# A change to a kernel

A Trainium2 kernel in Tile. Each change is traced through the code before it is run; then its result is given, and at the end why.

## The inputs

The reference program's inputs, by name, type and shape:

~~~text
x: float32 [16, 1024, 64]
adj: int32 [1024, 1024]
L0_gnn_W: float32 [64, 64]
L0_gnn_a: float32 [128, 1]
L1_gnn_w0: float32 [1, 1]
L1_gnn_b0: float32 [1]
L1_gnn_wa: float32 [64]
L1_gnn_ba: float32 [64]
L2_gnn_W: float32 [64, 64]
L2_gnn_a: float32 [128, 1]
L3_gnn_Wh: float32 [4, 64, 64]
L3_gnn_bh: float32 [4, 64]
L3_gnn_Wo: float32 [64, 256]
L3_gnn_bo: float32 [64]
L3_gnn_gamma: float32 [64]
L3_gnn_beta: float32 [64]
~~~

## The kernel

This version passes the check below. Parts that the changes do not touch are left out, as marked.

~~~python
from contextlib import ExitStack
import concourse.bass as bass
import concourse.tile as tile
from concourse import bass_isa, mybir
from concourse.masks import make_identity
from concourse._compat import with_exitstack
F32 = mybir.dt.float32
F32R = mybir.dt.float32r
BF16 = mybir.dt.bfloat16
I32 = mybir.dt.int32
AF = mybir.ActivationFunctionType
ALU = mybir.AluOpType
AX = mybir.AxisListType
P = 128
FLT_MAX = 3.4028234e38
LN_EPS = 1e-5
ALPHA = 0.2
# ... lines 18 to 46 left out
):
    nc = tc.nc
    B, N, D = x.shape
    C = N // P
    H = L3_Wh.shape[0]
    HD = H * D
    NP = HD // P
    GB = 4
    NG = B // GB
    HALF = N // 2
    CH = C // 2
    const = ctx.enter_context(tc.tile_pool(name="const", bufs=1))
    xpool = ctx.enter_context(tc.tile_pool(name="x", bufs=1))
    small = ctx.enter_context(tc.tile_pool(name="small", bufs=4))
    ep = ctx.enter_context(tc.tile_pool(name="ep", bufs=2))
    ps_s = ctx.enter_context(tc.tile_pool(name="ps_s", bufs=2, space=bass.MemoryType.PSUM))
# ... lines 63 to 85 left out
        pt = ps_t.tile([P, HALF], F32, tag="t", name="wt")
# ... lines 87 to 107 left out
    def normalized(y, dst, n, sq):
        st = small.tile([P, n], F32, tag="ln_sum", name="ln_sum")
# ... lines 110 to 118 left out
        rstd = small.tile([P, n], F32, tag="ln_rstd", name="ln_rstd")
# ... lines 120 to 124 left out
        pt = ps_s.tile([P, N], F32, tag="s", name=f"pxT_{b}")
# ... lines 126 to 130 left out
    waiting = []
    def behind(step):
        waiting.append(step)
# ... lines 134 to 158 left out
    def gat_layer(pool, b, w, w2, masks, name):
# ... lines 160 to 177 left out
        total = small.tile([P, C], F32, tag="total", name=f"total_{name}_{b}")
        held = {}
# ... lines 180 to 191 left out
        def finish(o):
            rt = small.tile([P, C], F32, tag="rt", name="rt")
# ... lines 194 to 210 left out
    with tc.tile_pool(name="gT", bufs=1) as gtp:
        gT = gtp.tile([P, C, N], F32, tag="gT", name="gT")
        with tc.tile_pool(name="l0m", bufs=1) as l0m, tc.tile_pool(name="stage", bufs=2) as stage, tc.tile_pool(
# ... lines 214 to 256 left out
        GD = GB * D
        with tc.tile_pool(name="l1", bufs=1) as l1:
            for g in range(NG):
# ... lines 260 to 283 left out
                top = l1.tile([P, GD], F32, tag="top", name=f"top{g}", bufs=2)
                nc.vector.tensor_reduce(top, s.rearrange("p c f -> p f c"), AX.X, ALU.max)
                gtop = l1.tile([P, GD], F32, tag="gtop", name=f"gtop{g}", bufs=2)
# ... lines 287 to 330 left out
    with tc.tile_pool(name="l2", bufs=2) as l2:
# ... lines 332 to 353 left out
    def heads(b):
# ... lines 355 to 375 left out
        held = {}
        def scores(n, ic):
# ... lines 378 to 386 left out
            if ic % CH == 0:
                held["total", n, ic // CH] = small.tile([P, CH, 2], F32, tag="total2", name="total2")
            total = held["total", n, ic // CH]
# ... lines 390 to 404 left out
        def finish(n, q, o, total):
            rt = small.tile([P, CH, 2], F32, tag="rt2", name="rt2")
# ... lines 407 to 419 left out
    def head_out(b):
# ... lines 421 to 450 left out
        total = small.tile([P, C], F32, tag="total", name=f"total3_{b}")
        held = {}
        def scores(ic):
            s = ps_s.tile([P, N], F32, tag="s", name="s")
            for h in range(2):
                cols = slice(h * HALF, (h + 1) * HALF)
# ... lines 457 to 460 left out
            row_exp(l3, s, masks[ic], e, total[:, ic : ic + 1])
# ... lines 462 to 468 left out
        def finish(o):
            rt = small.tile([P, C], F32, tag="rt", name="rt")
            nc.vector.reciprocal(rt, total)
            v = ep.tile([P, C, D], F32, tag="v", name="v")
            nc.vector.tensor_tensor(v, o, bc_last(rt, D), ALU.mult)
            nc.vector.tensor_tensor(v, v, bc_mid(bo, C), ALU.add)
            leaky(v, v)
            m = ep.tile([P, C, D], F32, tag="m", name="m")
            res = ep.tile([P, C, D], F32, tag="res", name="res")
# ... lines 478 to 515 left out
):
    nc = tc.nc
    B, N, D = x.shape
    C = N // P
    H = L3_Wh.shape[0]
    HD = H * D
    NP = HD // P
    GB = 4
    NG = B // GB
    HALF = N // 2
    CH = C // 2
    const = ctx.enter_context(tc.tile_pool(name="const", bufs=1))
    xpool = ctx.enter_context(tc.tile_pool(name="x", bufs=1))
    small = ctx.enter_context(tc.tile_pool(name="small", bufs=4))
    ep = ctx.enter_context(tc.tile_pool(name="ep", bufs=2))
# ... lines 531 to 534 left out
    for g in range(NG):
        t = xpool.tile([P, C, GB, D], F32, tag=f"x{g}", name=f"x{g}")
        xg.append(t)
    def xb(b):
        return xg[b // GB][:, :, b % GB, :]
    def x_pair(b, c):
        return xg[b // GB][:, c, b % GB : b % GB + 2, :].rearrange("p b d -> p (b d)")
# ... lines 542 to 546 left out
    ident16 = const.tile([P, P], BF16, tag="ident16", name="ident16")
    nc.vector.tensor_copy(ident16, ident)
# ... lines 549 to 552 left out
    most_var = const.tile([P, GB * C], F32, tag="most_var", name="most_var")
# ... lines 554 to 561 left out
        pt = ps_t.tile([P, HALF], F32, tag="t", name="wt")
# ... lines 563 to 595 left out
    def normalizing(y, sq, late):
        n, t = y.shape[1], {}
        def mean():
            st = small.tile([P, n], F32, tag="ln_sum", name="ln_sum")
            nc.vector.tensor_reduce(st, y, AX.X, ALU.add)
            t["mean"] = small.tile([P, n], F32, tag="ln_mean", name="ln_mean")
            nc.vector.tensor_scalar(t["mean"], st, 1.0 / D, None, ALU.mult)
# ... lines 603 to 605 left out
        def scale():
            vs = small.tile([P, n], F32, tag="ln_vs", name="ln_vs")
            nc.vector.tensor_reduce(vs, sq, AX.X, ALU.add)
            ve = small.tile([P, n], F32, tag="ln_ve", name="ln_ve")
            nc.vector.tensor_scalar(ve, vs, 1.0 / D, LN_EPS, ALU.mult, ALU.add)
            rstd = small.tile([P, n], F32, tag="ln_rstd", name="ln_rstd")
            if late:
                nc.gpsimd.tensor_tensor(rstd, ve, neg_half, ALU.pow)
                return rstd
            root, step = inverse_root(rstd, ve)
            def first():
                root()
                soon.append(step)
            roots.append(first)
            return rstd
        return mean, centre, scale
    def moments(st):
        n = st.shape[1]
        t = {k: small.tile([P, n], F32, tag=f"bn_{k}", name=f"bn_{k}") for k in ("mean", "d", "var", "rstd", "shift")}
        v = nc.vector
        v.tensor_tensor(t["d"], st[:, :, 1], st[:, :, 4], ALU.subtract)
        v.tensor_tensor(t["var"], st[:, :, 2], st[:, :, 5], ALU.add)
        v.tensor_tensor(t["mean"], st[:, :, 1], st[:, :, 4], ALU.add)
        v.scalar_tensor_tensor(t["d"], t["d"], 0.25, t["d"], ALU.mult, ALU.mult)
        v.tensor_scalar(t["var"], t["var"], 1.0 / D, LN_EPS, ALU.mult, ALU.add)
        v.tensor_tensor(t["var"], t["var"], t["d"], ALU.add)
        root, step = inverse_root(t["rstd"], t["var"])
        def finish():
            step()
            v.scalar_tensor_tensor(t["shift"], t["mean"], -0.5, t["rstd"], ALU.mult, ALU.mult)
            return t["rstd"], t["shift"]
        return root, finish
    def scaled(dst, src, moments, rows):
        rstd, shift = moments
        for c in rows:
            nc.scalar.activation(
                dst[:, c, :], src[:, c, :], AF.Identity,
                bias=shift[:, c : c + 1], scale=rstd[:, c : c + 1],
            )
    def leaky(dst, v):
        nc.vector.scalar_tensor_tensor(dst, v, ALPHA, v, ALU.mult, ALU.max)
    waiting = []
    def behind(step, lag):
        waiting.append(step)
# ... lines 650 to 654 left out
    aT = const.tile([P, C, N], BF16, tag="aT", name="aT")
    adj_low = const.tile([P, C], F32, tag="adj_low", name="adj_low")
    adj_v = adj.rearrange("(p c) n -> c p n", c=C)
    def load_adj(stage):
        tiles = []
        for c in range(C):
            tiles.append(stage.tile([P, N], I32, tag="adj", name=f"adj{c}", bufs=C))
            nc.sync.dma_start(tiles[c], adj_v[c])
        return tiles
    def adjacency(stage, a_sb, c, copy):
# ... lines 665 to 668 left out
        def turn():
# ... lines 670 to 672 left out
            for k in range(C):
                nc.tensor.transpose(h["p"][:, k, :], gr_v[:, k, :], ident16)
        def back():
            copy(aT[:, :, c * P : (c + 1) * P], h["p"])
# ... lines 677 to 681 left out
    def gat_weights(W, a, name, zero_mean, queue):
# ... lines 683 to 685 left out
        ind = const.tile([P, 2 if zero_mean else 4], F32, tag=f"{name}_ind", name=f"{name}_ind")
        s12 = const.tile([P, B // 2, C, 4], F32, tag=f"{name}_s", name=f"{name}_s")
        sums = const.tile([P, B, C], F32, tag=f"{name}_sums", name=f"{name}_sums")
        checks.append((s12, sums))
# ... lines 690 to 693 left out
        return dict(wd=wd, w1=w1, w4=w4, ind=ind, s12=s12, sums=sums, a=a_sb)
    def gat_setup(w, name, zero_mean):
# ... lines 696 to 700 left out
        def scores():
# ... lines 702 to 708 left out
            for i in range(2):
                rows = slice(i * D, (i + 1) * D)
                nc.vector.tensor_copy(w4[rows, i : i + 1], wa[rows, 0:1])
                nc.vector.tensor_copy(w4[rows, 2 + i : 3 + i], wa[rows, 1:2])
        def rows():
            for r in range(4):
                rows = slice(r * 32, (r + 1) * 32)
# ... lines 716 to 718 left out
        def others():
            h["less"] = const.tile([P, P], F32, tag=f"{name}_less", name=f"{name}_less")
            nc.vector.tensor_copy(h["less"], ident)
            for i in range(2):
                rows = slice(i * D, (i + 1) * D)
                end = (i + 1) * D - 1
                nc.vector.tensor_scalar(
                    h["less"][rows, rows], ident[rows, rows], ident[rows, end : end + 1], None, ALU.subtract
                )
                nc.vector.tensor_copy(ind[rows, i : i + 1], ident[rows, end : end + 1])
        def project():
# ... lines 730 to 733 left out
            for i in range(2):
                rows = slice(i * D, (i + 1) * D)
# ... lines 736 to 738 left out
        if not zero_mean:
# ... lines 740 to 742 left out
    def gat_layer(w, name, zero_mean, own, room=None):
        w1, w4, ind, s12, sums, w_out = (w[k] for k in ("w1", "w4", "ind", "s12", "sums", "out"))
        F = D - 1 if zero_mean else D
        xT, G, pgs, pq, vals, only, stats = {}, {}, {}, {}, {}, {}, {}
        if not zero_mean:
            ring = [gp.tile([P, C, 32], F32, tag=f"only{r}", name=f"only{r}", bufs=1) for r in range(4)]
            for t in ring:
                nc.gpsimd.memset(t, 0.0)
        def prep_x(b, h):
            if h == 0:
                if room and b == 0:
                    xT[b] = room["xT"]()
                else:
                    t = gp.tile([P, N], F32, tag="xT", name=f"xT_{name}_{b}")
                    xT[b] = [t[:, i * HALF : (i + 1) * HALF] for i in range(2)]
            pt = ps_t.tile([P, CH, P], F32, tag="t", name="pxT")
            for j in range(CH):
                nc.tensor.transpose(pt[:, j, :], x_pair(b, h * CH + j), ident)
            nc.scalar.copy(xT[b][h], pt.rearrange("p j q -> p (j q)"))
        def prep_s(b, chunks):
            if 0 in chunks:
                pq[b] = ps_t.tile([P, HALF], F32, tag="t", name="ps12")
            for c in chunks:
                nc.tensor.matmul(
                    pq[b][:, 4 * c : 4 * c + 4], xT[b][c // CH][:, c % CH * P : (c % CH + 1) * P], w4,
                    start=True, stop=True,
                )
# ... lines 770 to 787 stand in the diff
            q = small.tile([P, C, 2], F32, tag="q", name="q")
            nc.scalar.activation(q, s2, AF.Exp, bias=up, scale=ALPHA - 1.0)
            pq[b] = (p, q, up)
        def scores_G(b, h):
            if (b, h) == (0, 1) and not zero_mean:
                parts = [ps_a.tile([P, HALF], F32, tag="acc", name="pg") for _ in range(2)]
                pgs[b, h] = parts
            else:
                pg = room["g"]() if room and b == 0 else ps_g.tile([P, 2, HALF], F32, tag="g", name="pg")
                parts = [pg[:, i, :] for i in range(2)]
                pgs[b, h] = [pg]
            for i in range(2):
                rows = slice(i * D, (i + 1) * D)
                nc.tensor.matmul(parts[i], w1[rows, :], xT[b][h][rows, :], start=True, stop=True)
        def exps_G(b, h):
            if h == 0:
                G[b] = gp.tile([P, 2, N], F32, tag="G", name=f"G_{name}_{b}")
            cols = slice(h * HALF, (h + 1) * HALF)
            parts = pgs[b, h]
            for i, part in enumerate(parts):
                dst = G[b][:, :, cols] if len(parts) == 1 else G[b][:, i, cols]
                nc.scalar.activation(dst, part, AF.Exp, bias=pq[b][2], scale=1.0 - ALPHA)
        def prep_G(b, h):
            scores_G(b, h)
            exps_G(b, h)
        def prep_v(b):
            p = pq[b - b % 2][0][:, :, b % 2]
            v = gp.tile([P, C, D], F32, tag="vals", name=f"vals_{name}_{b}", bufs=3)
            for c in range(C):
                nc.scalar.activation(v[:, c, :F], xb(b)[:, c, :F], AF.Copy, scale=p[:, c : c + 1])
            if zero_mean:
                nc.scalar.copy(v[:, :, F], p)
            else:
                only[b] = ring[b % 4]
                nc.scalar.copy(only[b][:, :, b % 2], p)
            vals[b] = v
# ... lines 824 to 829 stand in the diff
                e = gp.tile([P, N], F32, tag="e", name="e", bufs=7 if zero_mean else 10)
                nc.vector.scalar_tensor_tensor(
                    e, G[b - b % 2][:, b % 2, :], pq[b - b % 2][1][:, k, b % 2 : b % 2 + 1], aT[:, k, :],
                    ALU.max, ALU.mult,
                )
                return e
            def product(k, e):
                if k == 0:
                    held["y"] = ps_a.tile([P, HALF], F32, tag="acc", name=f"y_{name}_{b}")
                    if begins and not zero_mean:
                        pair["t"] = ps_u.tile([P, HALF], F32, tag="u", name=f"u_{name}_{b}")
# ... lines 841 to 845 left out
                if zero_mean:
                    return
                held[k] = e
                for kk in range(k - 3, k + 1) if k % 4 == 3 else ():
                    ee = held.pop(kk)
                    for h in range(2):
                        r = kk % 2 * 2 + h
                        nc.tensor.matmul(
                            pair["t"][r * 32 : (r + 1) * 32, :], only[b][:, kk, :],
                            ee[:, h * HALF : (h + 1) * HALF], start=begins and kk < 2, stop=closes and kk >= C - 2,
                        )
            def evict():
                y = ep.tile([P, HALF], F32, tag="y", name=f"yT_{name}_{b}")
                nc.scalar.copy(y, held["y"])
                held["s"] = y
                if closes and not zero_mean:
                    t = gp.tile([P, HALF], F32, tag="ysum", name=f"ysum_{name}_{b}")
                    nc.scalar.copy(t, pair["t"])
                    pair["ysum"] = t
            def project():
                y = held["s"]
                if zero_mean:
# ... lines 868 to 876 left out
                if begins:
                    n = 4 if joint else 2
                    at = 0 if joint else b % 2 * 2
                    tot = pos[0][:, CH * D : CH * D + n * CH].rearrange("p (j f) -> p j f", f=n)
                    for j in range(CH):
                        nc.tensor.matmul(
                            tot[:, j, :], pair["ysum"][:, j * P : (j + 1) * P], ind[:, at : at + n],
                            start=True, stop=True,
                        )
                    pair["tot"] = tot
                for j in range(CH):
                    for h, po in enumerate(pos):
                        rows = slice(h * D, (h + 1) * D)
# ... lines 890 to 894 left out
            def divide():
                pos, tot = held["p"]
                held["v"] = ep.tile([P, C, D], F32, tag="v", name="v")
                if not zero_mean:
                    if begins:
                        n = 2 if joint else 1
                        total = sums[:, b : b + n, :]
                        nc.vector.tensor_scalar(
                            total.rearrange("p u (h j) -> p u h j", h=2),
                            pair["tot"].rearrange("p j (u h) -> p u h j", h=2), 1e-30, None, ALU.max,
                        )
                        pair["r"] = small.tile([P, n, C], F32, tag="rt0", name="rt")
                        nc.vector.reciprocal(pair["r"], total)
# ... lines 908 to 917 stand in the diff
                for h, po in enumerate(pos):
                    if zero_mean:
                        for j in range(CH):
                            c = h * CH + j
                            nc.scalar.activation(
                                held["v"][:, c, :], po[:, j // 2, j % 2, :], AF.Copy, scale=rt[:, c : c + 1]
                            )
                        continue
                    nc.vector.tensor_tensor(
                        held["v"][:, h * CH : (h + 1) * CH, :].rearrange("p (t c) d -> p t c d", t=2), po,
                        rt[:, h * CH : (h + 1) * CH].rearrange("p (t c) -> p t c", t=2).unsqueeze(3).to_broadcast(
# ... lines 929 to 957 stand in the diff
                    return
                scaled(xb(b), held["m"], (rstd, shift), range(C))
            ends = [evict, project, divide, residual, norm, root, shift, store]
            if zero_mean:
                ends.insert(3, quotients)
            return unit, product, ends
        slots = {}
        def at(t, k, task):
            slots.setdefault((t, k), []).append(task)
        work = [attention(b) for b in range(B)]
        if zero_mean:
            ends = [(1, 1), (1, 3), (1, 4), (1, 5), (2, 0), (2, 1)]
            ends = [*ends, (2, 1), (2, 1), (4, 0)], [*ends, (2, 3), (2, 5), (3, 4)]
        else:
            ends = (
                [(1, 3), (1, 5), (1, 7), (2, 0), (2, 1), (2, 1), (2, 1), (4, 0)],
                [(1, 3), (1, 7), (2, 1), (2, 2), (2, 3), (2, 5), (2, 7), (3, 4)],
            )
        for b in range(B):
# ... lines 977 to 982 stand in the diff
                places = [(1, 0), (1, 1), (1, 1), (1, 1), *places[4:]]
            for task, (t, k) in zip(work[b][2], places):
                at(b + t, k, task)
        ahead = []
        for b in range(0, B, 2):
            halves = (range(CH), range(CH, C)) if zero_mean else (range(C), ())
            chain = [
                lambda b=b: prep_x(b, 0), lambda b=b: prep_x(b, 1), *(lambda b=b, c=c: prep_s(b, c) for c in halves),
                lambda b=b: prep_top(b), lambda b=b: prep_p(b), lambda b=b: prep_G(b, 0),
                lambda b=b: prep_G(b, 1), lambda b=b: prep_v(b), lambda b=b: prep_v(b + 1),
            ]
            if zero_mean:
                places = (-2, 0), (-2, 1), (-2, 5), (-2, 6), (-2, 7), (-1, 1), (-1, 4), (-1, 6), (-1, 2), (0, 4)
            else:
                places = (-3, 3), (-3, 3), (-3, 7), (-3, 7), (-2, 1), (-2, 3), (-2, 7), (-1, 3), (-1, 4), (0, 4)
            if b == 0 and not zero_mean:
# ... lines 999 to 1002 left out
            if b == 2 and not zero_mean:
                places = (-2, 4), (-2, 5), (-2, 6), (-2, 6), (-2, 6), (-2, 7), (-1, 1), *places[7:]
            for task, (t, k) in zip(chain, places):
# ... lines 1006 to 1009 left out
                else:
                    ahead.append(task)
        if room:
            ahead[-3:-1] = [lambda f=f, h=h: f(0, h) for f in (scores_G, exps_G) for h in range(2)]
        def go(extra, opening=()):
            for (t, k), todo in extra.items():
                for task in todo:
                    at(t, k, task)
            with tc.manual_schedule(engines=in_order):
                for task in opening:
                    task()
                for t in range(B + 1):
                    for k in range(C):
                        catch_up()
                        if t < B:
                            unit, product, _ = work[t]
                            e = unit(k)
                            behind(lambda product=product, k=k, e=e: product(k, e), LAG if zero_mean else 2 * LAG)
                        elif t == B and k == 0:
                            drain()
                        if t < B or (t == B and k < own):
                            for task in slots.get((t, k), []):
                                task()
            return [
                task for t in range(B, B + 3) for k in range(C) for task in slots.get((t, k), []) if (t, k) >= (B, own)
# ... lines 1035 to 1040 left out
    sums = const.tile([P, B, H + 1, C], F32, tag="sums", name="sums")
    bo, gamma, beta = (const.tile([P, D], F32, tag=k, name=k) for k in ("bo", "gamma", "beta"))
    def layer3_weights(pool):
# ... lines 1044 to 1071 left out
        def project():
# ... lines 1073 to 1075 left out
            for n in range(NP):
                for i in range(2):
                    rows = slice(i * D, (i + 1) * D)
# ... lines 1079 to 1082 left out
    def nodes_adj(c):
        a_sb = l3.tile([P, N], I32, tag="e", name=f"adj3_{c}", bufs=11)
        nc.sync.dma_start(a_sb, adj_v[c])
        def convert():
# ... lines 1087 to 1090 left out
            own = aN[:, c, c * P : (c + 1) * P]
            nc.vector.tensor_tensor(own, own, ident16, ALU.max)
        return convert
    xT2, hTs, shifts, vals, zs, zTs = {}, {}, {}, {}, {}, {}
    def shift_of(key, sq):
# ... lines 1096 to 1101 left out
        top = small.tile([P, 1], F32, tag="top", name="top")
        nc.vector.tensor_reduce(top, pn[:, : 2 * n], AX.X, ALU.max)
        gtop = small.tile([P, 1], F32, tag="gtop", name="gtop")
        nc.gpsimd.partition_all_reduce(gtop, top, P, bass_isa.ReduceOp.max)
        sh = small.tile([P, 1], F32, tag="shift", name="shift", bufs=6)
        shifts[key] = sh
        def below():
            nc.scalar.activation(sh, gtop, AF.Identity, bias=headroom, scale=-1.0)
        soon.append(below)
    def prep_x(b):
# ... lines 1112 to 1115 left out
        for h, pt in enumerate(pts):
            nc.scalar.copy(xT2[b][:, h * HALF : (h + 1) * HALF], pt)
    def prep_v(b):
        v = l3a.tile([P, C, D], F32, tag="vals", name=f"vals_{b}")
        nc.scalar.copy(v[:, :, : D - 1], xb(b)[:, :, : D - 1])
        nc.vector.memset(v[:, :, D - 1 : D], 1.0)
        vals[b] = v
    def prep_h(b, n, h):
        pts = two_banks("phT")
        cols = slice(h * HALF, (h + 1) * HALF)
        for i, pt in enumerate(pts):
            rows = slice(i * D, (i + 1) * D)
# ... lines 1128 to 1130 left out
        for i, pt in enumerate(pts):
# ... lines 1132 to 1136 left out
            nc.scalar.copy(hTs[b + i, n][0][:, cols], pt)
    def prep_sq(b, n, h):
        cols = slice(h * HALF, (h + 1) * HALF)
# ... lines 1140 to 1142 left out
    def heads(b, n):
        held = {}
        def scores(k, h):
            s = ps_s.tile([P, 2, HALF], F32, tag="s", name="s")
            hT = hTs[b, n][0]
            cols = slice(h * HALF, (h + 1) * HALF)
            for i in range(2):
                rows = slice(i * D, (i + 1) * D)
# ... lines 1151 to 1156 left out
        def mask(k, h, e):
            nc.vector.tensor_tensor(e, e, bc_mid(aT[:, k, h * HALF : (h + 1) * HALF], 2), ALU.mult)
            return e
        def product(k, h, e):
# ... lines 1161 to 1167 left out
            if k == C - 1:
                if h == 0:
                    held["y"] = l3.tile([P, 2, HALF], F32, tag="y", name=f"yT_{b}_{n}", bufs=1)
                nc.scalar.copy(held["y"][:, h, :], held[h])
                if h and not late:
                    rows = dram.tile([2, N], F32, tag="rows", name=f"rows_{b}_{n}")
# ... lines 1174 to 1178 left out
                    nc.sync.dma_start(
                        sums[:, b, 2 * n : 2 * n + 2, :], rows.rearrange("i (p j) -> p i j", j=C)
                    )
        def project_T():
# ... lines 1183 to 1185 left out
            part = [slice(i * D, (i + 1) * D) for i in range(2)]
# ... lines 1187 to 1191 left out
            for h in range(2):
                for i in range(2):
                    nc.scalar.copy(zTs[b][part[i], n, h * HALF : (h + 1) * HALF], pt[part[h], i, :])
        def inverse():
            rt = small.tile([P, 2, C], F32, tag="rt3", name="rt3")
            nc.vector.reciprocal(rt, sums[:, b, 2 * n : 2 * n + 2, :])
            rows = dram.tile([2, N], F32, tag="inverse", name=f"inverse_{b}_{n}")
            nc.sync.dma_start(rows.rearrange("i (p j) -> p i j", j=C), rt)
# ... lines 1200 to 1206 left out
        def project(q):
# ... lines 1208 to 1215 left out
            total = sums[:, b, 2 * n : 2 * n + 2, q * CH : (q + 1) * CH]
            nc.vector.tensor_copy(total.rearrange("p i (t c) -> p t c i", t=2), o[:, :, :, P : P + 2])
            rt = small.tile([P, 2, CH], F32, tag="rt3", name="rt3")
            nc.vector.reciprocal(rt, total)
            v = l3.tile([P, CH, P], F32, tag="v3", name="v3", bufs=1)
            for i in range(2):
                cols = slice(i * D, (i + 1) * D)
                nc.vector.tensor_tensor(
                    v[:, :, cols].rearrange("p (t c) d -> p t c d", t=2), o[:, :, :, cols],
                    rt[:, i].rearrange("p (t c) -> p t c", t=2).unsqueeze(3).to_broadcast([P, 2, 2, D]), ALU.mult,
# ... lines 1226 to 1236 left out
    def prep_out(b):
        def z_T():
            pt = ps_s.tile([P, C, P], F32, tag="s", name="pzT")
            for h in range(2):
                part = slice(h * CH, (h + 1) * CH)
                for c in range(h * CH, (h + 1) * CH):
                    nc.tensor.transpose(pt[:, c, :], zs[b][:, c, :], ident)
                nc.scalar.copy(
                    zTs[b][:, NP - 1, h * HALF : (h + 1) * HALF], pt[:, part].rearrange("p c q -> p (c q)")
                )
        held = {}
# ... lines 1248 to 1255 left out
        def h_2T(first=0):
# ... lines 1257 to 1262 left out
            if b == B - 1:
                nc.scalar.activation(sq, pt, AF.Square)
                nc.scalar.copy(hT[:, 0, :], pt)
                return
            nc.scalar.copy(hT[:, 0, :], pt)
# ... lines 1268 to 1273 left out
        def h_2v():
# ... lines 1275 to 1278 left out
            nc.scalar.copy(v, pt)
# ... lines 1280 to 1284 left out
    def head_out(b):
        held = {}
        def scores(k):
            s = ps_s.tile([P, 2, HALF], F32, tag="s", name="s")
            hT = hTs[b][0]
            for i in range(2):
                rows = slice(i * D, (i + 1) * D)
# ... lines 1292 to 1344 left out
        def gather():
            v = turned()
            rt = small.tile([P, C], F32, tag="rt4", name="rt4")
# ... lines 1348 to 1355 left out
        def last_quotient():
            total = sums[:, b, H, :]
# ... lines 1358 to 1362 left out
            nc.vector.tensor_copy(total.rearrange("p (h j) -> p j h", h=2), held["tot"])
            rt = small.tile([P, C], F32, tag="rt4", name="rt4")
# ... lines 1365 to 1368 left out
        def statistics(src):
            st = small.tile([P, C, 6], F32, tag="bn2", name="bn2", bufs=2)
            for c in range(C):
                nc.vector.bn_stats(st[:, c, :], src[:, c, :])
            d, var, mean, rstd = (
# ... lines 1374 to 1383 left out
        def last_norms():
            v, m = held["v"], held["m"]
            mean, rstd = statistics(v)
# ... lines 1387 to 1392 left out
            mean, rstd = statistics(v)
# ... lines 1394 to 1408 left out
            nc.vector.tensor_tensor(m, v, bc_last(held["rstd"], D), ALU.mult)
# ... lines 1410 to 1421 left out
        def stats_of(src, key):
            st = small.tile([P, C, 6], F32, tag="bn2", name="bn2", bufs=2)
# ... lines 1424 to 1426 left out
            if b < B - 2:
                roots.append(held["root"])
        def layer_stats():
# ... lines 1430 to 1432 left out
            held["m"] = ep.tile([P, C, D], F32, tag="m", name="m", bufs=4)
# ... lines 1434 to 1450 left out
        def shifted():
            mean, rstd = held["n2"]
            shift = small.tile([P, C], F32, tag="ln_ve", name="ln_shift")
            nc.vector.scalar_tensor_tensor(shift, mean, -1.0, rstd, ALU.mult, ALU.mult)
            held["n2"] = rstd, shift
        def step_2():
            held["n2"] = held["n2"]()
        def rows_2():
            res = ep.tile([P, C, D], F32, tag="m", name="res", bufs=4)
            scaled(res, held["m"], held["n2"], range(C))
            nc.sync.dma_start(out[b].rearrange("(p c) d -> p c d", c=C), res)
        def finish():
            res = ep.tile([P, C, D], F32, tag="m", name="res", bufs=4)
            nc.vector.tensor_tensor(res, held["m"], bc_last(held["rstd"], D), ALU.mult)
# ... lines 1465 to 1485 left out
    def layer1_scales():
# ... lines 1487 to 1491 left out
        for k, n in (("c0", D**0.5), ("b0", 1.0), ("wa", None)):
            size = small.tile([P, 1], F32, tag="size", name="size")
            nc.vector.scalar_tensor_tensor(size, l1[k], -1.0, l1[k], ALU.mult, ALU.max)
            if n:
                nc.vector.scalar_tensor_tensor(spread, size, n, spread, ALU.mult, ALU.add)
            else:
                nc.vector.tensor_tensor(spread, spread, size, ALU.mult)
        l1["spread"] = spread
    his, los = {}, {}
    def prep_l1(g, q):
        h = {}
        x = xg[g][:, :, 2 * q : 2 * q + 2, :].rearrange("p c b d -> p c (b d)")
        def size():
# ... lines 1505 to 1519 left out
        def exponents():
            wa, ba, t, pf = l1["wa"], l1["ba"], h["t"], h["pf"]
            top = small.tile([P, 1], F32, tag="top1", name="top1")
            nc.vector.tensor_scalar(t, pf, wa, None, ALU.mult, ALU.max, accum_out=top)
            nc.vector.tensor_tensor(top, top, ba, ALU.add)
            down = small.tile([P, 1], F32, tag="down1", name="down1")
            nc.vector.scalar_tensor_tensor(down, ba, HEADROOM_1, top, ALU.add, ALU.subtract)
            nc.scalar.activation(t, pf, AF.Exp, bias=down, scale=wa)
        def back():
# ... lines 1529 to 1536 left out
            nc.scalar.copy(hi, pe)
            nc.vector.tensor_tensor(h["f"], h["f"], pe, ALU.mult)
            nc.vector.tensor_tensor(lo, pe, hi.bitcast(F32), ALU.subtract)
        def weighted():
            hi, lo = his[g][:, :, q, 0, :], los[g][:, :, q, 0, :]
            nc.scalar.copy(hi, h["f"])
            nc.vector.tensor_tensor(lo, h["f"], hi.bitcast(F32), ALU.subtract)
        return [size, decay, above, log, feature, turn, exponents, back, weighted]
# ... lines 1545 to 1547 left out
    with tc.tile_pool(name="ps_g", bufs=1, space=bass.MemoryType.PSUM, reuse_waits="tile") as ps_g, tc.tile_pool(
        name="ps_u", bufs=2, space=bass.MemoryType.PSUM, reuse_waits="tile"
    ) as ps_u, tc.tile_pool(name="gat0", bufs=2, reuse_waits="tile") as gp:
        later = {}
        def first(setup, ahead):
# ... lines 1553 to 1559 left out
            later["tasks", "w3"] = layer3_weights(gp)
# ... lines 1561 to 1564 left out
            x_0, x_1, s_0, _, top, p, G_0, G_1, exp_0, exp_1, v = ahead
            gr, tr, cp, later["below"] = zip(*(
                adjacency(pool, tiles[c], c, nc.scalar.copy if c in (1, 3, 4) else nc.vector.tensor_copy)
# ... lines 1568 to 1573 left out
            return [
                warm, turn, x_0, weights, x_1, gr[0], tr[0], s_0, gr[1], cp[0], tr[1], gr[2], top, cp[1], tr[2], G_0,
# ... lines 1576 to 1578 left out
        def close_stage():
            later["stage"].close()
            l1["pool"] = l1_pools.enter_context(
                tc.tile_pool(name="l1a", bufs=2, side="right", reuse_waits="tile")
# ... lines 1583 to 1588 left out
        extra = {}
        for t, k in ((2, "w2"), (4, "w3")):
            for i, n in enumerate((1, 2, 3, 4)):
                extra[t, n] = [lambda k=k, i=i: later["tasks", k][i]()]
        for q, todo in enumerate(l1_tasks):
            t = 7 + 2 * q
            places = (t, 0), (t, 2), (t, 4), (t, 6), (t + 2, 2), (t + 2, 7), (t + 3, 5)
            for place, task in zip(places, todo):
                extra.setdefault(place, []).append(task)
# ... lines 1598 to 1600 left out
        extra.setdefault((0, 7), []).append(setup[-1])
        for c, place in enumerate(((1, 5), (1, 6), (2, 0), (2, 2), (2, 5), (2, 6), (3, 0), (3, 2))):
            extra.setdefault(place, []).append(later["below"][c])
        extra.setdefault((3, 4), []).extend([close_stage, layer1_scales])
        ending = go(extra, opening)
    l2_ahead, l2_go = gat_layer(later["w2"], "l2", True, 2, room=dict(
        xT=lambda: [ep.tile([P, C, D], F32, tag="v", name="xT").rearrange("p c d -> p (c d)") for _ in range(2)],
# ... lines 1608 to 1611 left out
    with tc.tile_pool(name="l1", bufs=2, reuse_waits="tile") as pool:
# ... lines 1613 to 1625 left out
        def average(g, ic, po, st):
# ... lines 1627 to 1636 left out
            for b in range(GB):
                nc.vector.bn_stats(st[:, ic * GB + b, :], y[:, b, :])
        ending[0]()
        for i, task in enumerate([l1_tasks[q][-2 + i] for q in range(2) for i in range(2)]):
            for k in range(2 * i, 2 * i + 2):
                (nc.scalar.copy if k % 2 else nc.vector.tensor_copy)(aR[:, k, :], aT[:, k, :])
            task()
        last = ending[1:]
        for g in range(NG):
            ahead = [[] for _ in range(C)]
            for q in range(2 if g + 1 < NG else 0):
                for ic, task in zip((q, q, q, q, q + 1, q + 2, q + 2, q + 4, q + 5), prep_l1(g + 1, q)):
                    ahead[ic].append(task)
            if g + 1 == NG:
                for ic, task in zip((1, 2, 3, 3, 4, 5, 6, 6), l2_ahead):
                    ahead[ic].append(task)
            st = pool.tile([P, C * GB, 6], F32, tag="st1", name=f"st{g}")
            for ic in range(C):
                po = product_l1(g, ic)
                average(g, ic, po, st)
# ... lines 1657 to 1660 left out
            root, finish = moments(st)
            def shift(mo=mo, end=finish):
                mo["n"] = end()
            def rows(c, y=y, mo=mo):
                scaled(y, y, mo["n"], range(c * 8, c * 8 + 8))
            last = [root, shift] + [lambda c=c, rows=rows: rows(c) for c in range(C * GB // 8)]
    l1_pools.close()
    l3a = ctx.enter_context(tc.tile_pool(name="l3a", bufs=2, side="right", reuse_waits="tile"))
    slots, mids = {}, {}
# ... lines 1670 to 1672 left out
    def at(b, j, task, where=slots):
        where.setdefault((b, j), []).append(task)
    for c in range(C):
        convert = {}
        at(0, c, lambda c=c, convert=convert: convert.update(go=nodes_adj(c)))
        at((c + 1) // BURSTS, (c + 1) % BURSTS, lambda convert=convert: convert["go"]())
    for b in range(B):
# ... lines 1680 to 1684 left out
        places = [(5, mids), (5, mids), (5, slots), (9, mids), (9, mids), (9, slots), (10, slots), (11, mids), (12, mids)]
        places += [(18, mids), *((j, slots) for j in (18, 19, 19, 20, 22, 24, 24, 24, 25, 28))]
        if b == E - 2:
            places[9:] = [(16, mids), (16, slots), (17, slots), (18, mids), (19, slots), (20, slots), (21, mids)]
        elif b == E - 1:
            ends = []
        elif b == E:
            places[3], ends = (7, mids), []
        for task, (j, where) in zip(chain + ends, places):
            t = min(j // BURSTS, E - b)
            at(b + t, j - t * BURSTS, task, where)
# ... lines 1696 to 1714 left out
        at(3, j, lambda j=j: look(known[2 * j : 2 * j + 2]))
    ahead = []
    for b in range(0, B, 2):
        for t, j, task, where in (
# ... lines 1719 to 1729 left out
        ):
            if b + t < 0:
                ahead.append(task)
            else:
                at(b + t, j, task, where)
    gat = ExitStack()
    gp = gat.enter_context(tc.tile_pool(name="gat2", bufs=2, reuse_waits="tile"))
    for task in l2_ahead[8:]:
        task()
    l1_psum.close()
    with tc.tile_pool(name="ps_g", bufs=1, space=bass.MemoryType.PSUM, reuse_waits="tile") as ps_g, tc.tile_pool(
        name="ps_p", bufs=1, space=bass.MemoryType.PSUM, reuse_waits="tile"
    ) as ps_p:
        places = [(15, j) for j in (0, 1, 2, 3, 4, 5, 6, 7)]
# ... lines 1744 to 1756 stand in the diff
    ps_s = ctx.enter_context(tc.tile_pool(name="ps_s", bufs=3, space=bass.MemoryType.PSUM, reuse_waits="tile"))
    rings["s"] = ps_s
    aN = l3.tile([P, C, N], BF16, tag="aN", name="aN", bufs=1)
    dram = ctx.enter_context(tc.tile_pool(name="dram", bufs=2, space=bass.MemoryType.DRAM))
    def tasks(where, b, j):
        for task in where.get((b, j), []):
            task()
    plan = []
    for b in range(B):
        units = work[b][0][0] + work[b][1][0]
        outer = outs[b - 1][1][0] if b else []
        for j in range(BURSTS):
# ... lines 1769 to 1774 left out
            plan.append((b, j, burst))
# ... lines 1776 to 1791 left out
    def check(i, ap, op, bound):
        t = small.tile([P, B * (H + 1) * C], F32, tag="ok", name="ok", bufs=1)[:, : ap.shape[1]]
        nc.vector.tensor_scalar(t, ap, bound, None, op)
        nc.vector.tensor_reduce(flags[:, i : i + 1], t, AX.X, ALU.min)
    known = []
    for s12, s in checks:
        known.append((s12.rearrange("p b c f -> p (b c f)"), ALU.is_ge, -MOST_SCORE))
        known.append((s12.rearrange("p b c f -> p (b c f)"), ALU.is_le, MOST_SCORE))
        known.append((s.rearrange("p b c -> p (b c)"), ALU.is_ge, LEAST_SUM))
    known += [(adj_low, ALU.is_le, 0.0), (l1["spread"], ALU.is_le, MOST_SPREAD), (most_var, ALU.is_le, MOST_VAR)]
    all_sums = sums.rearrange("p b h c -> p (b h c)")
    known.append((all_sums[:, : B * (H + 1) * C - C], ALU.is_ge, LEAST_SUM))
# ... lines 1804 to 1809 left out
    check(len(known), sums[:, E, H, :], ALU.is_ge, LEAST_SUM)
    least = small.tile([P, 1], F32, tag="least", name="least")
    nc.vector.tensor_reduce(least, flags, AX.X, ALU.min)
# ... lines 1813 to 1815 left out
    nc.vector.tensor_reduce(least1, pl[:1, :P], AX.X, ALU.min)
    nc.vector.tensor_scalar(redo, least1, -1.0, 1.0, ALU.mult, ALU.add)
def kernel_body(tc, *args):
    nc = tc.nc
    with tc.tile_pool(name="flag", bufs=1) as fp:
# ... lines 1821 to 1830 left out
_OUTS = [((16, 1024, 64), "float32")]
def kernel(**inputs):
# ... lines 1833 to 1839 left out
    for name in _INS:
        a = _np.ascontiguousarray(inputs[name])
        arrays[f"in_{name}_dram"] = a
        args.append(nc.dram_tensor(f"in_{name}_dram", a.shape, _mybir.dt.from_np(a.dtype), kind="ExternalInput").ap())
    for i, (shape, dtype) in enumerate(_OUTS):
        dt = _mybir.dt.from_np(_np.dtype(dtype))
        args.append(nc.dram_tensor(f"out_{i}_dram", shape, dt, kind="ExternalOutput").ap())
# ... lines 1847 to 1849 left out
    got = tuple(r.results[0][f"out_{i}_dram"] for i in range(len(_OUTS)))
    return got[0]
~~~

## The check

Each version is built for the chip and then run in the instruction-level simulator with its race detector on. The run must end, and the outputs must be finite and agree with the reference within bounds. A version can fail by a data race, a semaphore race, a deadlock, NaN or inf, wrong values, a read of memory that it has not written, or a refusal by the build. The simulator fills memory that was never written with NaN and refuses most reads of bytes that still belong to an earlier tile. Tile gives a tile its slot at its first write; tiles of one tag take their slots in the order in which the code first writes them, while other ready work may be reordered; a deadlock over slots is found when the kernel is built.

## Change 1, to the kernel above

~~~diff
--- before.py
+++ after.py
@@ -770,18 +770,27 @@
         def prep_top(b):
             pt = pq[b]
             s = s12[:, b // 2]
-            nc.vector.tensor_copy(s, pt[:, : 4 * C].rearrange("p (c f) -> p c f", f=4))
+            got = pt[:, : 4 * C].rearrange("p (c f) -> p c f", f=4)
             top = small.tile([P, 1], F32, tag="top", name="top")
-            nc.vector.tensor_reduce(top, s[:, :, 2:4], AX.XY, ALU.max)
+            if zero_mean:
+                nc.vector.tensor_reduce(top, got[:, :, 2:4], AX.XY, ALU.max)
+                nc.scalar.copy(s, got)
+            else:
+                nc.vector.tensor_copy(s, got)
+                nc.vector.tensor_reduce(top, s[:, :, 2:4], AX.XY, ALU.max)
             gtop = small.tile([P, 1], F32, tag="gtop", name="gtop")
             nc.gpsimd.partition_all_reduce(gtop, top, P, bass_isa.ReduceOp.max)
             pq[b] = gtop
         def prep_p(b):
             gtop = pq[b]
             down = small.tile([P, 1], F32, tag="down", name="down")
-            nc.vector.tensor_scalar(down, gtop, -1.0, None, ALU.mult)
             up = small.tile([P, 1], F32, tag="up", name="up")
-            nc.vector.tensor_scalar(up, gtop, 1.0 - ALPHA, None, ALU.mult)
+            if zero_mean:
+                nc.scalar.mul(down, gtop, -1.0)
+                nc.scalar.mul(up, gtop, 1.0 - ALPHA)
+            else:
+                nc.vector.tensor_scalar(down, gtop, -1.0, None, ALU.mult)
+                nc.vector.tensor_scalar(up, gtop, 1.0 - ALPHA, None, ALU.mult)
             s2 = s12[:, b // 2, :, 2:4]
             p = small.tile([P, C, 2], F32, tag="p", name="p")
             nc.scalar.activation(p, s2, AF.Exp, bias=down)
@@ -824,6 +833,10 @@
         def attention(b):
             held = {}
             pair = stats.setdefault(b // 2, {})
+            four = zero_mean and b < B - 4
+            size = GB if four else 2
+            mine = b % size
+            group = stats.setdefault((size, b // size), {})
             joint = not zero_mean and b < B - 2
             begins, closes = b % 2 == 0 or not joint, b % 2 == 1 or not joint
             def unit(k):
@@ -908,10 +921,9 @@
                     held["r"] = pair["r"][:, b % 2 if joint else 0, :]
                     quotients()
                     return
-                total = sums[:, b, :]
-                nc.vector.tensor_scalar(total.rearrange("p (h t c) -> p t c h", h=2, t=2), tot, 1e-30, None, ALU.max)
                 rt = small.tile([P, C], F32, tag="rt", name="rt")
-                nc.vector.reciprocal(rt, total)
+                for where, put in ((rt, nc.vector.reciprocal), (sums[:, b, :], nc.scalar.copy)):
+                    put(where.rearrange("p (h t c) -> p t c h", h=2, t=2), tot)
                 held["r"] = rt
             def quotients():
                 pos, rt = held["p"][0], held["r"]
@@ -929,29 +941,30 @@
                             [P, 2, 2, D]
                         ), ALU.mult,
                     )
-                held["m"] = ep.tile([P, C, D], F32, tag="m", name="m", bufs=4)
+                pool, bufs = (gp, 6) if zero_mean else (ep, 4)
+                held["m"] = pool.tile([P, C, D], F32, tag="m", name="m", bufs=bufs)
                 nc.scalar.activation(held["m"], held["v"], AF.Exp)
             def residual():
                 v, m = held["v"], held["m"]
                 nc.vector.scalar_tensor_tensor(v, v, 0.0, xb(b), ALU.max, ALU.add)
                 nc.vector.scalar_tensor_tensor(m, m, 1.0, v, ALU.min, ALU.add)
             def norm():
-                if b % 2 == 0:
-                    pair["st"] = small.tile([P, 2 * C, 6], F32, tag="bn", name="bn")
-                st = pair["st"]
+                if mine == 0:
+                    group["st"] = (gp if four else small).tile([P, size * C, 6], F32, tag="bn", name="bn")
+                st = group["st"]
                 for c in range(C):
-                    nc.vector.bn_stats(st[:, b % 2 * C + c, :], held["m"][:, c, :])
-                if b % 2:
-                    pair["end"] = moments(st)
+                    nc.vector.bn_stats(st[:, mine * C + c, :], held["m"][:, c, :])
+                if mine == size - 1:
+                    group["end"] = moments(st)
             def root():
-                if b % 2:
-                    stats[b // 2]["end"][0]()
+                if mine == size - 1:
+                    group["end"][0]()
             def shift():
-                if b % 2:
-                    stats[b // 2]["n"] = stats[b // 2]["end"][1]()
+                if mine == size - 1:
+                    group["n"] = group["end"][1]()
             def store():
-                rows = slice(b % 2 * C, (b % 2 + 1) * C)
-                rstd, shift = (t[:, rows] for t in stats[b // 2]["n"])
+                rows = slice(mine * C, (mine + 1) * C)
+                rstd, shift = (t[:, rows] for t in group["n"])
                 if zero_mean and b >= B - 4:
                     nc.vector.tensor_tensor(held["m"], held["m"], bc_last(rstd, D), ALU.mult)
                     nc.vector.tensor_tensor(xb(b), held["m"], bc_last(shift, D), ALU.add)
@@ -977,6 +990,8 @@
             places = ends[b % 2]
             if not zero_mean and b % 2 == 0 and b < B - 2:
                 places = [(1, 3), (2, 5), (2, 7), (3, 0), (3, 1), (3, 1), (3, 1), (4, 0)]
+            if zero_mean and b < B - 4:
+                places = [*places[:-1], ((5, 6), (5, 0), (4, 4), (4, 0))[b % GB]]
             if zero_mean and b == B - 4:
                 places = [*places[:-1], (4, 3)]
             if zero_mean and b == B - 1:
@@ -1744,13 +1759,15 @@
         extra = {p: [task] for p, task in zip(places, ahead)}
         for p, task in zip(((0, 0), (0, 1), (0, 3), (0, 7), (1, 3), (1, 7)), last):
             extra.setdefault(p, []).append(task)
+        def own_nodes():
+            for c in range(C):
+                own = aT[:, c, c * P : (c + 1) * P]
+                nc.vector.tensor_tensor(own, own, ident16, ALU.max)
+        extra.setdefault((B, 1), []).append(own_nodes)
         ending = l2_go(extra)
     gat.close()
     for j, task in enumerate(ending):
         at(0, j, task)
-    for c in range(C):
-        own = aT[:, c, c * P : (c + 1) * P]
-        nc.vector.tensor_tensor(own, own, ident16, ALU.max)
     early.close()
     l3 = ctx.enter_context(tc.tile_pool(name="l3", bufs=2, reuse_waits="tile"))
     ps_h = ctx.enter_context(tc.tile_pool(name="ps_h", bufs=1, space=bass.MemoryType.PSUM, reuse_waits="tile"))
~~~

### Trace

1. The hunks in order.
   - `prep_top`: `got` is a view of PSUM tile `pt`. With `zero_mean`, VectorE reduces it and ScalarE copies it to `s`.
   - `prep_p`: with `zero_mean`, `down` and `up` move to `nc.scalar.mul`.
   - `attention`: new `four`, `size`, `mine` and `group`, the last keyed `(size, b // size)` in `stats`.
   - `divide`: the 1e-30 floor goes. The reciprocal reads `tot` directly, and ScalarE copies `tot` into `sums`.
   - `quotients`: tag "m" moves from `ep` (4 buffers) to `gp` (6 buffers) for `zero_mean`.
   - `norm`, `root`, `shift`, `store`: indexed by `mine`; `st` comes from `gp` if `four`, else `small`.
   - Places: stores for b < B-4 are moved.
   - The diagonal update of `aT` becomes `own_nodes`, at slot (B, 1).

2. `prep_top`. Is every operand legal and written first? `got` is [128, 8, 4] fp32 of `pq[b]`, written by `prep_s` for c = 0..7 at columns 4c to 4c+3, which is all 32 columns. VectorE and ScalarE may both read PSUM. Both readers use one bank, and Tile serialises a same-bank pair of two engines within a tensor. `s` is written by `nc.scalar.copy(s, got)` before `prep_p` reads `s2`. The maximum covers the same values as before. This closes.

3. `prep_p`. `nc.scalar.mul(down, gtop, -1.0)` reads an SBUF [128, 1] tile written by `partition_all_reduce`. The results `down` and `up` are later bias operands of ScalarE. The Trainium skill's VectorE page, for its own engine and for a ScalarE accumulator output, says that a same-engine read-after-write needs a semaphore; Tile emits those waits. This closes.

4. `group` keys. Can a tuple key meet the integer keys of `pair`? `stats.setdefault(b // 2, {})` uses integers and `(size, b // size)` uses tuples, so they are distinct. With B = 16: b = 0..3 gives (4, 0), b = 8..11 gives (4, 2), b = 12, 13 gives (2, 6), and b = 14, 15 gives (2, 7). With `zero_mean` false the size is 2 throughout, as before.

5. Is `group["n"]` set before each store? For b = 3, norm is at (5, 1), root at (5, 3) and shift at (5, 5). The stores are b = 0 at (5, 6), b = 1 at (1+5, 0) = (6, 0), b = 2 at (6, 4) and b = 3 at (7, 0). All follow (5, 5). For b = 8..11, shift is at (13, 5) and the stores at (13, 6), (14, 0), (14, 4) and (15, 0). For b = 12, 13: norm of 13 is at (15, 1), shift at (15, 5), and the stores at (16, 3) and (16, 4). Order closes.

6. Statistics shapes. `st` is [128, 32, 6] for size 4, and rows `mine*8` to `mine*8+7` are each written once by `bn_stats`. `moments` gets n = 32, which the layer 1 call with `C * GB` = 32 also gives it, so the "bn_" tags grow by nothing and `most_var` has 32 columns. `st` of b = 8..11 in `gp` is last read by `moments` at (12+1, 1), before the layer ends. This closes.

7. Slots of "m", 6 buffers in `gp`. Batch b is first written by `quotients` at (b+1, 5). Batch 6 writes at (7, 5) and takes the slot of batch 0, freed at (5, 6). Batch 7 at (8, 5) takes that of batch 1, freed at (6, 0). Batch 15 takes that of batch 9, stored at (14, 0). Within the loop the ring does not block.

8. `divide`. Does dropping the floor give inf? `reciprocal` reads `tot`, a PSUM sum of exponentials; the destination view `p (h t c) -> p t c h` covers 2·2·2 = 8 columns, all of `rt`. A zero sum would need a row with no surviving neighbour, and the inputs that decide that are not printed. The copy to `sums` keeps the later LEAST_SUM check. Nothing printed makes it fail.

9. `own_nodes` at (16, 1). Is it reached, and after the last `unit`? `t == B and k < own` with own = 2 admits k = 0 and 1. The last `unit` is at (15, 7), and Tile tracks the write after those reads. The `l3` code that reads `aT` comes later. This closes.

10. Lifetime of "m" against its pool. Which tasks run after the layer? `go` returns those at or beyond (16, 2), and then the code does `gat.close()` and `at(0, j, task)` for each. For b = 15, places are `[(1, 0), (1, 1), (1, 1), (1, 1), *places[4:]]`, so `quotients` runs at (16, 1) inside. But residual is at (17, 0), norm at (17, 1) and store at (18, 4). For b = 14, store is at (18, 0); for b = 12 and 13, (16, 3) and (16, 4). All of these touch `held["m"]`.

11. Does the pool outlive them? Before, "m" lay in `ep`, entered on `ctx` for the whole kernel. Now it is in `gp`, which is `gat2` inside `gat`, closed before those tasks are issued. The change puts `st` of b >= 12 in `small`, but `pool, bufs = (gp, 6) if zero_mean` has no such exception. So four tiles are read and written after their pool's close, and `early.close()` and `l3` follow, which can take the same space.

12. What follows? A tile's release depends on all its accessors, so tiles of `l3` over that space (`aN`, 16 KiB; "e", 11 buffers of 4 KiB) wait for the late residual and stores. Those are placed at (0, j) among the head units of batch 0. In the passing layers the engines are held in code order by `manual_schedule(engines=in_order)`. An exponential at (0, 0) that waits for the slot of "m" holds the VectorE mask behind it, and the residual stands after that mask: a cycle. The schedule of that phase and exact addresses are left out. If instead the release is counted at the close, the late read meets bytes of a new tile, which would be G; a refusal of the access would be H.

13. Space. `gat2` grows by 6 × 2048 + 2 × 768 = 13,824 bytes per partition; the total cannot be formed.

14. Weighing. Steps 2 to 9 close or show no failure. Step 11 is certain on every schedule: tiles are used past their pool's close. The forecast is that the kernel fails there, most likely as a slot wait that can never end, with a read of reused bytes next in likelihood.

Verdict before the run: it deadlocks (chance of passing: 12 in 100).

### Result

The version deadlocked.

~~~text
DeadlockException: Deadlock detected!
Tile s_5811 (needed by I-5812, InstMatmult from kernel.py::1166) is waiting for a slot of tag 's' (without tag= or offset=, a tile's tag is its name) of pool 'ps_s' (bufs=3); all of that tag's slots are held by s_5796, s_5801, s_5806.
If the tiles on a line above must be live at the same time, raise bufs= for their tag or give some of them another tag.
  line 1864, in kernel: with _tile.TileContext(nc) as tc:
~~~

## Trying a fix

Step 11 found it: "m" of batches 12 to 15 outlives `gat2`. The score matmul I-5812 wants tile s_5811 while s_5796, s_5801 and s_5806 hold all 3 slots, likely because their exponentials wait, as step 12 describes. Those four batches need `ep`, as `st` has `small`.

~~~diff
--- before.py
+++ after.py
@@ -942,5 +942,5 @@
                         ), ALU.mult,
                     )
-                pool, bufs = (gp, 6) if zero_mean else (ep, 4)
+                pool, bufs = (gp, 6) if four else (ep, 4)
                 held["m"] = pool.tile([P, C, D], F32, tag="m", name="m", bufs=bufs)
                 nc.scalar.activation(held["m"], held["v"], AF.Exp)
~~~

`four` holds for batches 0 to 11, whose last store is at (15, 0), inside `gat2`. Batches 12 to 15 take the four `ep` buffers, as in the passing kernel, so no layer 2 tile is used after the close. No pool grows. A slip hidden by the deadlock could remain, such as a zero sum in `divide` without its floor or a late hazard around `own_nodes`; neither shows in the printed lines. Chance of passing: 86 in 100.

The patched version passed the check.

The patch cures the fault for the check; the patched version was not run on a chip. The run does not test the link through the exponentials, a guess at left-out lines, nor the floor in `divide` alone. "no layer 2 tile is used after the close" is too wide: "m" of batches 12 to 15 still is, from `ep`. The patch gives up `gat2` buffers for those four batches.

## Why change 1 failed

A tile that is used after its pool closes holds its space until its last access, and later tiles over that space wait for it. Where the order puts such a wait ahead of that last access, neither can proceed. A pool that stays open past the last access which the code issues avoids this. That "m" is used late follows from the order of `go`, `gat.close()` and `at(0, j, task)`. The message gives only a wait, and the link from "m" to it is inferred, though the patch, which changes only the pool of these four tiles, removes the deadlock. Before the change every "m" lay in `ep`, which is entered on `ctx` and outlives the tasks that `go` returns.

On a chip. The build stops while the instructions are being ordered, so no program exists and nothing reaches a chip.

The trace in hindsight. The forecast was right. Steps 10 and 11 decided it: the late tasks were listed, `own` = 2 was applied, and "So four tiles are read and written after their pool's close" was set beside the unguarded condition. Step 7's place (b+1, 5) for `quotients` does not hold for b = 15, which runs it at (16, 1) as step 10 says; its conclusion is not changed, since batch 9 is stored at (14, 0).

Step 12 guessed, on left-out lines, which engine order closes the cycle. It did not name the PSUM tag where the wait surfaced, but its link through "e" fits the message. The result settles step 12's open alternatives: the build found a deadlock before any late read or refusal of the access. The patched version keeps the other changed lines and passed, which supports the conclusions of steps 2 to 9 together, step 7's only for batches 0 to 11, without testing any of them alone. The dropped floor gave no failure on the check's inputs.

To carry over. When a tile moves to another pool in a software-pipelined loop, list the tasks that run after that pool closes and check whether any still touches the tile, the last batches first. A build message about full PSUM slots can be a symptom of such a tile in SBUF.
